# Gated latent cross-attention followed by a top-4 mixture of eight experts

A Trainium2 kernel in raw Bass, and a series of changes to it. Each change is traced through the code, then its result is given.

`program` builds an attention phase and then an expert phase that share `acc`, `ident` and `ffn_gate`. Attention runs `NQ` = 4 trips of `HQ` = 4 heads, and most of its matmuls use `three_pass` on high and low halves that the scalar, vector and gpsimd engines prepare. The expert phase routes each row to four of eight experts and loops over items of up to `CAP` = 512 rows: gpsimd gathers rows into `xg`, the tensor engine runs three layers with weight units streamed through `raw`, `w_hi` and `w_lo`, and gpsimd scatter-adds `y_sb` into the output. In each item the scalar, vector and tensor engines load a width number in `by_width` and branch to the code for that width. Counting semaphores such as `tables_ready`, `rows_stored`, `unit_lo` and `y_free` order the engines.

## The inputs

The reference program's inputs, by name, type and shape:

~~~text
x: float32 [8, 112, 512]
ctx_512: float32 [8, 375, 128]
g_xattn: float32 [1]
g_ffn: float32 [1]
L0_xattn_Wq: float32 [2048, 512]
L0_xattn_w_kc_q: float32 [16, 128, 384]
L0_xattn_w_kc_kv: float32 [16, 128, 128]
L0_xattn_W_qr: float32 [16, 384, 64]
L0_xattn_W_kr: float32 [16, 128, 64]
L0_xattn_Wo: float32 [512, 2048]
L0_ffn_router_w: float32 [512, 8]
L0_ffn_w1: float32 [8, 512, 1024]
L0_ffn_w2: float32 [8, 1024, 1024]
L0_ffn_w3: float32 [8, 1024, 512]
~~~

## The kernel

This version passes the check below. Parts that the changes do not touch are left out, as marked.

~~~python
from contextlib import ExitStack
import numpy as np
import concourse.bass as bass
from concourse import mybir
ALU = mybir.AluOpType
ACT = mybir.ActivationFunctionType
AX_X = mybir.AxisListType.X
F32 = mybir.dt.float32
F32R = mybir.dt.float32r
U32 = mybir.dt.uint32
P = 128
B, S, D = 8, 112, 512
L, DC = 375, 128
LC, LP = 3, 125
LE = 376
H, KH, DQ, R = 16, 128, 384, 64
HQ = 4
NQ = H // HQ
DK = D // P
QC = DQ // P
NC2 = 2
TC = B * S // NC2
EPS = 1e-5
def three_pass(mm, out, lhs_hi, lhs_lo, rhs_hi, rhs_lo, first, last):
    mm(out, lhs_hi, rhs_hi, start=first, stop=False)
    mm(out, lhs_hi, rhs_lo, start=False, stop=False)
    return mm(out, lhs_lo, rhs_hi, start=False, stop=last)
def build_attention(nc, io, keep):
    acc, ident, ffn_gate = keep["acc"], keep["ident"], keep["ffn_gate"]
    with ExitStack() as ctx:
        def sb(name, shape, dt=F32):
            return ctx.enter_context(nc.sbuf_tensor(name, shape, dt))
        def sem(name):
            return ctx.enter_context(nc.semaphore(name))
        def psum(name, shape):
            return ctx.enter_context(nc.psum_tensor(name, shape, F32))
# ... lines 37 to 65 left out
        xn = setup.enter_context(nc.sbuf_tensor("xn", [S, B, D], F32))
        kvr = setup.enter_context(nc.sbuf_tensor("kvr", [LP, B * LC, DC], F32))
        kv_raw = setup.enter_context(nc.sbuf_tensor("kv_raw", [LP, B * LC, DC], F32))
        kv_rot = setup.enter_context(nc.sbuf_tensor("kv_rot", [LP, B * LC, DC], F32))
        cos_k = setup.enter_context(nc.sbuf_tensor("cos_k", [LP, LC, DC], F32))
        sin_k = setup.enter_context(nc.sbuf_tensor("sin_k", [LP, LC, DC], F32))
# ... lines 72 to 81 left out
        qhk_hi = queries.enter_context(nc.sbuf_tensor("qhk_hi", [P, 2, TC], F32R))
        qhk_lo = queries.enter_context(nc.sbuf_tensor("qhk_lo", [P, 2, TC], F32R))
        roped = queries.enter_context(nc.sbuf_tensor("roped", [P, 2, QC, TC], F32))
        turned = queries.enter_context(nc.sbuf_tensor("turned", [P, 2, QC, TC], F32))
        g_mat = queries.enter_context(nc.sbuf_tensor("g_mat", [P, 2, QC, DC], F32))
# ... lines 87 to 144 left out
        def latent_bank(c, i):
            return (bank_b + bank_q + bank_b[0:1])[QC * c + i]
        def score_bank(b, hh):
            return bank_b[(HQ * b + hh + 1) % 3]
        ROPE = [(0, 1, 2), (3, 4, 5, 6, 7)]
        KV_ORDER = (3, 4, 5, 6, 0, 1, 2, 7)
# ... lines 151 to 159 left out
        def wait_roped(engine, b):
            kind = 0 if b in ROPE[0] else 1
            engine.wait_ge(kvr_ready[kind], ROPE[kind].index(b) + 1)
        block = ctx.enter_context(nc.Block())
        HEAD_DMAS = 6 * 16
        @block.sync
        def _(sp):
            def load_head(h, s):
                for dst, name in ((wq_raw, "wq"), (wc_raw, "wc"), (wqr, "wqr"), (wkr, "wkr"), (wkv, "wkv"), (wo, "wo")):
                    sp.dma_start(dst[:, s], io[name][h]).then_inc(head_loaded[s], 16)
            for c in range(4):
                sp.dma_start(acc[:, 2 * c:2 * c + 2, :], io["x"].rearrange("(b s) d -> s b d", s=S)[:, 2 * c:2 * c + 2, :]).then_inc(x_loaded[c], 16)
            sp.dma_start(gate_col[:], io["g_xattn"].partition_broadcast(P)).then_inc(gate_loaded, 16)
            sp.dma_start(ffn_gate[:], io["g_ffn"].partition_broadcast(P)).then_inc(gate_loaded, 16)
            sp.dma_start(cos_k[:], io["cos_k"]).then_inc(kv_loaded, 16)
            sp.dma_start(sin_k[:], io["sin_k"]).then_inc(kv_loaded, 16)
            sp.dma_start(kv_raw[:].rearrange("p (b c) d -> p b c d", c=LC),
                         io["ctx"].rearrange("b (c p) d -> p b c d", p=LP)).then_inc(kv_loaded, 16)
            sp.dma_start(ident[:], io["ident"]).then_inc(ident_loaded, 16)
            load_head(0, 0)
            sp.dma_start(cos_q[:], io["cos_q"]).then_inc(const_loaded, 16)
            sp.dma_start(sin_q[:], io["sin_q"]).then_inc(const_loaded, 16)
            load_head(1, 1)
            with sp.Fori(0, H // 2 - 1) as i:
                for s in range(2):
                    sp.wait_ge(w_ready, 2 * (2 * i + s) + 2)
                    sp.sem_inc(w_slot_free, 1)
                    sp.wait_ge(gm_done, 2 * i + s + 1)
                    load_head(2 * i + s + 2, s)
        @block.gpsimd
        def _(pool):
            pool.memset(kvT_hi[:, :, L:LE].bitcast(F32), 0.0).then_inc(pad_ready, 1)
            pool.memset(kvT_lo[:, :, L:LE].bitcast(F32), 0.0).then_inc(pad_ready, 1)
            def low_part(h, s):
                pool.wait_ge(w_hi_ready, 2 * h + 1)
                pool.tensor_tensor(wq_lo[:, s], wq_raw[:, s], wq_hi[:, s].bitcast(F32), ALU.subtract).then_inc(w_ready, 1)
                pool.wait_ge(w_hi_ready, 2 * h + 2)
                pool.tensor_tensor(wc_lo[:, s], wc_raw[:, s], wc_hi[:, s].bitcast(F32), ALU.subtract).then_inc(w_ready, 1)
            pool.wait_ge(kv_loaded, 48)
            rope_context(nc.gpsimd, 1)
            pool.wait_ge(const_loaded, 32)
            with pool.Fori(0, NQ) as j:
                low_part(HQ * j, 0)
                low_part(HQ * j + 1, 1)
                for k in range(HQ):
                    for c in range(2):
                        for i in range(QC):
                            pool.wait_ge(swap_ready, QC * (2 * (HQ * j + k) + c) + i + 1)
                            v = turned[:, c, i, :].rearrange("p (b s) -> p b s", s=S)
                            pool.tensor_tensor(v, v, sin_q[:, i:i + 1, :].to_broadcast([P, B // 2, S]), ALU.mult).then_inc(sine_ready, 1)
                    if k + 2 < HQ:
                        low_part(HQ * j + k + 2, k % 2)
                for b in range(B):
                    for hh in range(HQ):
                        pool.wait_ge(inv_ready, HQ * (B * j + b) + hh + 1)
                        pool.tensor_tensor(probs[:, hh, :], probs[:, hh, :], rinv[:, hh:hh + 1].to_broadcast([S, L]), ALU.mult).then_inc(prob_ready, 1)
        @block.scalar
        def _(act):
# ... lines 218 to 223 left out
            for n in range(B):
                act.wait_ge(setup_T, n + 1)
                nc.scalar.activation(xnT_hi[:, :, n * S:(n + 1) * S], bank_b[n % 3][:, 0:DK * S].rearrange("p (k s) -> p k s", k=DK),
                                     ACT.Copy).then_inc(setup_hi, 1)
            for n, b in enumerate(KV_ORDER, B):
                at = slice(LC * b, LC * (b + 1))
                wait_roped(act, b)
                nc.scalar.activation(kvr_hi[:, at, :], kvr[:, at, :], ACT.Copy).then_inc(kvr_hi_ready, 1)
                act.wait_ge(setup_T, n + 1)
                nc.scalar.activation(kvT_hi[:, b, 0:L], bank_b[n % 3][:, 0:L], ACT.Copy).then_inc(setup_hi, 1)
            with act.Fori(0, NQ) as j:
                def g_and_m(k):
# ... lines 236 to 239 left out
                    nc.scalar.activation(g_mat[:, k % 2, :, :], bank_g[0][:, 0:QC * DC].rearrange("p (c d) -> p c d", c=QC),
                                         ACT.Copy).then_inc(g_ready, 1)
                    nc.scalar.activation(m_hi[:, k, :], bank_m[:, :], ACT.Copy, scale=tanh_gate[:]).then_inc(m_hi_ready, 1)
                def q_high(k):
                    for c in range(2):
                        act.wait_ge(q_done, 2 * (HQ * j + k) + c + 1)
                        nc.scalar.activation(qhk_hi[:, c, :], bank_q[c][:, 0:TC], ACT.Copy).then_inc(q_hi_ready, 1)
                def u_high(k, c):
                    act.wait_ge(u_done, 2 * (HQ * j + k) + c + 1)
                    nc.scalar.activation(u_hi[:, k, c * TC:(c + 1) * TC], bank_g[1 - c][:, 0:TC], ACT.Copy).then_inc(u_hi_ready, 1)
                def exp(b, hh):
                    n = HQ * (B * j + b) + hh
# ... lines 252 to 256 left out
                def w_high(k):
                    t = k % 2
                    act.wait_ge(head_loaded[t], HEAD_DMAS * (2 * j + k // 2 + 1))
                    if k >= 2:
                        act.wait_ge(lat_done, 2 * QC * (HQ * j + k - 1))
                    nc.scalar.activation(wq_hi[:, t], wq_raw[:, t], ACT.Copy).then_inc(w_hi_ready, 1)
                    nc.scalar.activation(wc_hi[:, t], wc_raw[:, t], ACT.Copy).then_inc(w_hi_ready, 1)
                w_high(0)
                act.wait_ge(tanh_ready, 1)
# ... lines 266 to 268 left out
                for k in range(HQ):
                    h = HQ * j + k
                    half = P // 2
                    for c in range(2):
                        for i in range(QC):
# ... lines 274 to 277 left out
                            lat = latent_bank(c, i)
                            nc.scalar.activation(turned[0:half, c, i, :], lat[half:P, 0:TC], ACT.Copy).then_inc(swap_half, 1)
                            nc.scalar.activation(turned[half:P, c, i, :], lat[0:half, 0:TC], ACT.Copy).then_inc(swap_ready, 1)
                    if k + 1 < HQ:
                        g_and_m(k + 1)
# ... lines 283 to 293 left out
                def context_hi(b):
                    g = B * j + b
                    act.wait_ge(cx_done, g + 1)
                    if b >= 2:
                        act.wait_ge(o_done, g - 1)
                    nc.scalar.activation(cx_hi[:, b % 2, :], bank_m[:, 0:HQ * S], ACT.Copy).then_inc(cx_hi_ready, 1)
                for b in range(B):
                    g = B * j + b
                    for hh in range(HQ):
# ... lines 303 to 306 left out
                        nc.scalar.activation(pT_hi[:, b % 2, :, hh * S:(hh + 1) * S],
                                             bank_g[hh % 2][0:LP, 0:LC * S].rearrange("p (c s) -> p c s", c=LC), ACT.Copy).then_inc(pT_hi_ready, 1)
                        if b + 1 < B:
                            exp(b + 1, hh)
# ... lines 311 to 314 left out
        def _(dve):
# ... lines 316 to 326 left out
            for b in range(B):
                nc.vector.tensor_scalar(xn[:, b, :], acc[:, b, :], mean_var[:, b, 0:1], rstd[:, b:b + 1],
                                        ALU.subtract, ALU.mult).then_inc(xn_ready, 1)
            for n in range(B):
                dve.wait_ge(setup_hi, n + 1)
                nc.vector.tensor_tensor(xnT_lo[:, :, n * S:(n + 1) * S], bank_b[n % 3][:, 0:DK * S].rearrange("p (k s) -> p k s", k=DK),
                                        xnT_hi[:, :, n * S:(n + 1) * S].bitcast(F32), ALU.subtract).then_inc(setup_lo, 1)
            dve.wait_ge(kv_loaded, 48)
            rope_context(nc.vector, 0)
            for n, b in enumerate(KV_ORDER, B):
                dve.wait_ge(setup_hi, n + 1)
                nc.vector.tensor_tensor(kvT_lo[:, b, 0:L], bank_b[n % 3][:, 0:L], kvT_hi[:, b, 0:L].bitcast(F32),
                                        ALU.subtract).then_inc(setup_lo, 1)
            dve.wait_ge(kvr_hi_ready, B)
            for kind in range(2):
                dve.wait_ge(kvr_ready[kind], len(ROPE[kind]))
            nc.vector.tensor_tensor(kvr_lo[:], kvr[:], kvr_hi[:].bitcast(F32), ALU.subtract).then_inc(kvr_lo_ready, 1)
            dve.wait_ge(const_loaded, 32)
            dve.wait_ge(tanh_ready, 1)
            with dve.Fori(0, NQ) as j:
                def m_low(k):
                    dve.wait_ge(m_hi_ready, HQ * j + k + 1)
                    nc.vector.scalar_tensor_tensor(out=m_lo[:, k, :], in0=bank_m[:, :], scalar=tanh_gate[:], in1=m_hi[:, k, :].bitcast(F32),
                                                   op0=ALU.mult, op1=ALU.subtract).then_inc(m_ready, 1)
                def q_low(k):
                    for c in range(2):
                        dve.wait_ge(q_hi_ready, 2 * (HQ * j + k) + c + 1)
                        nc.vector.tensor_tensor(qhk_lo[:, c, :], bank_q[c][:, 0:TC], qhk_hi[:, c, :].bitcast(F32), ALU.subtract).then_inc(q_ready, 1)
                def cosine_part(k, c, i):
                    n = QC * (2 * (HQ * j + k) + c) + i
                    dve.wait_ge(swap_ready, n + 1)
                    nc.vector.tensor_tensor(roped[:, c, i, :].rearrange("p (b s) -> p b s", s=S),
                                            latent_bank(c, i)[:, 0:TC].rearrange("p (b s) -> p b s", s=S),
                                            cos_q[:, i:i + 1, :].to_broadcast([P, B // 2, S]), ALU.mult).then_inc(cosine_ready, 1)
                def add_sine(k, c, i):
                    n = QC * (2 * (HQ * j + k) + c) + i
                    dve.wait_ge(cosine_ready, n + 1)
                    dve.wait_ge(sine_ready, n + 1)
                    nc.vector.tensor_tensor(roped[:, c, i, :], roped[:, c, i, :], turned[:, c, i, :], ALU.add).then_inc(rope_ready, 1)
                def u_low(k, c):
                    dve.wait_ge(u_hi_ready, 2 * (HQ * j + k) + c + 1)
                    nc.vector.tensor_tensor(u_lo[:, k, c * TC:(c + 1) * TC], bank_g[1 - c][:, 0:TC], u_hi[:, k, c * TC:(c + 1) * TC].bitcast(F32),
                                            ALU.subtract).then_inc(u_ready, 1)
                def row_max(b, hh):
                    n = HQ * (B * j + b) + hh
                    dve.wait_ge(sc_done, n + 1)
                    nc.vector.tensor_reduce(nmax[:, hh:hh + 1], score_bank(b, hh)[0:S, 0:L], AX_X, ALU.max,
                                            negate=True).then_inc(max_ready, 1)
                def invert_sum(b, hh):
                    n = HQ * (B * j + b) + hh
                    dve.wait_ge(exp_ready, n + 1)
                    nc.vector.reciprocal(rinv[:, hh:hh + 1], rowsum[:, hh:hh + 1]).then_inc(inv_ready, 1)
                def accumulate(b):
                    g = B * j + b
                    dve.wait_ge(o_done, g + 1)
                    nc.vector.tensor_tensor(acc[:, b, :], bank_q[b % 2][0:S, :], acc[:, b, :], ALU.add).then_inc(acc_ready, 1)
                def context_lo(b):
                    dve.wait_ge(cx_hi_ready, B * j + b + 1)
                    nc.vector.tensor_tensor(cx_lo[:, b % 2, :], bank_m[:, 0:HQ * S], cx_hi[:, b % 2, :].bitcast(F32),
                                            ALU.subtract).then_inc(cx_ready, 1)
                m_low(0)
                q_low(0)
# ... lines 389 to 412 left out
                for b in range(B):
                    g = B * j + b
                    for hh in range(HQ):
# ... lines 416 to 419 left out
                        nc.vector.tensor_tensor(pT_lo[:, b % 2, :, hh * S:(hh + 1) * S],
                                                bank_g[hh % 2][0:LP, 0:LC * S].rearrange("p (c s) -> p c s", c=LC),
                                                pT_hi[:, b % 2, :, hh * S:(hh + 1) * S].bitcast(F32), ALU.subtract).then_inc(pT_ready, 1)
                        if b + 1 < B:
                            invert_sum(b + 1, hh)
# ... lines 425 to 530 left out
                def turn(b, hh):
                    n = HQ * (B * j + b) + hh
                    pe.wait_ge(prob_ready, n + 1)
                    if HQ * b + hh >= 2:
                        pe.wait_ge(pT_ready, n - 1)
                    for c in range(LC):
                        last = nc.tensor.transpose(bank_g[hh % 2][0:LP, c * S:(c + 1) * S], probs[:, hh, c * LP:(c + 1) * LP], ident[0:S, 0:S])
                    last.then_inc(pT_done, 1)
# ... lines 539 to 576 left out
                        attend(B - 1, hh)
                for hh in range(HQ):
                    project(B - 1, hh)
E = 8
TOPK = 4
FI = 1024
FK = FI // P
CAP = 512
BLK = CAP // P
WIDTHS = tuple(range(CAP - P, CAP + 1, 32))
MAXOVF = TOPK * B * S // (CAP + 1)
NI = E + MAXOVF
NIT = 16
UNIT = 1024
NU = 16
RAW = 4
HOT = 3
AHEAD = 4
RING = 8
ROWS = B * S + CAP
def build_experts(nc, io, out, keep):
    acc, ident, ffn_gate = keep["acc"], keep["ident"], keep["ffn_gate"]
    assert B * S <= CAP + WIDTHS[0]
    with ExitStack() as ctx:
        def sb(name, shape, dt=F32):
            return ctx.enter_context(nc.sbuf_tensor(name, shape, dt))
        def sem(name):
            return ctx.enter_context(nc.semaphore(name))
        def psum(name, shape):
            return ctx.enter_context(nc.psum_tensor(name, shape, F32))
        xn_rows = nc.dram_tensor("xn_rows", [ROWS, D], F32, kind="Internal").ap()
        sum_rows = out
        bank_h = [psum(f"bank_h{i}", [P, 512]) for i in range(3)]
        bank_y = [psum(f"bank_y{i}", [P, 512]) for i in range(BLK)]
        bank_t = psum("bank_t", [P, 512])
        raw = sb("raw", [P, RAW, UNIT])
        w_hi = sb("w_hi", [P, RING, UNIT], F32R)
        w_lo = sb("w_lo", [P, RING, UNIT], F32R)
        iota = sb("iota", [S, CAP])
        pad_row = sb("pad_row", [P, BLK])
        pos_tab = sb("pos_tab", [S, NIT, B])
        row_tab = sb("row_tab", [S, NIT, B, 4], F32R)
        experts = sb("experts", [1, NIT], mybir.dt.int32)
        width_no = sb("width_no", [1, NIT], mybir.dt.int32)
        n_items = sb("n_items", [1, 1], mybir.dt.int32)
        idx_next = sb("idx_next", [P, BLK], U32)
        idx = sb("idx", [P, BLK], U32)
        gate_next = sb("gate_next", [P, BLK])
        gate = sb("gate", [P, BLK])
        lists = sb("lists", [P, BLK, 4])
        row_f = sb("row_f", [P, BLK])
        routing = ExitStack()
        def rb(name, shape, dt=F32):
            return routing.enter_context(nc.sbuf_tensor(name, shape, dt))
# ... lines 631 to 654 left out
        gates = rb("gates", [S, B, E])
        posm = rb("posm", [S, B, E])
        count = rb("count", [P, E])
        ovf = rb("ovf", [P, E])
        ovf_pair = rb("ovf_pair", [P, E, E])
        ovf_at = rb("ovf_at", [P, E])
        n_ovf = rb("n_ovf", [P, 1])
        sel = rb("sel", [P, E, E])
        items_f = rb("items_f", [P, NIT])
        width_f = rb("width_f", [1, E])
        gate_ovf = rb("gate_ovf", [S, E, B])
        routing.close()
        onehot = sb("onehot", [S, HOT, CAP], F32R)
        xg = sb("xg", [P, BLK, D])
        xT_hi = sb("xT_hi", [P, DK, CAP], F32R)
        xT_lo = sb("xT_lo", [P, DK, CAP], F32R)
        h_full = sb("h_full", [P, 2, CAP])
        h_hi = [sb(f"h{i}_hi", [P, FK, CAP], F32R) for i in (1, 2)]
        h_lo = [sb(f"h{i}_lo", [P, FK, CAP], F32R) for i in (1, 2)]
# ... lines 674 to 713 left out
        def turn_bank(n, i):
            return bank_y[i] if isinstance(n, int) else bank_t
        block = ctx.enter_context(nc.Block())
        TURN_H = (14, 15)
        TURN_W = (12, 13)
        LAG = 2
        def unit_of(m):
            return m // 2 if m < FK else m - FK + 4
        def items_count(eng):
            eng.wait_ge(tables_ready, 2)
            return eng.value_load(n_items[0:1, 0:1], min_val=E, max_val=NI)
        def by_width(eng, w, layers):
            no = eng.value_load(width_no[0:1, bass.ds(w, 1)], min_val=0, max_val=len(WIDTHS) - 1)
            def choose(at):
                if at == 0:
                    layers(WIDTHS[0])
                    return
                with eng.If(no > at - 1):
                    layers(WIDTHS[at])
                with eng.Else():
                    choose(at - 1)
            choose(len(WIDTHS) - 1)
        @block.sync
        def _(sp):
            def load(e, u):
                sp.dma_start(raw[:, u % RAW, :], io["units"][bass.ds(e, 1), u].rearrange("e p n -> (e p) n")).then_inc(raw_loaded[u % RAW], 16)
            for dst, name in ((router, "router"), (before, "before"), (upper, "upper"), (ones, "ones"), (token_row, "token_row"),
                              (expert_id, "expert_id"), (pad_row, "pad_row")):
                sp.dma_start(dst[:], io[name]).then_inc(route_loaded, 16)
            sp.dma_start(iota[:], io["iota"].partition_broadcast(S)).then_inc(route_loaded, 16)
            for u in range(AHEAD):
                load(0, u)
            sp.dma_start(sum_rows[0:B * S, :].rearrange("(b s) d -> s b d", s=S), acc[:]).then_inc(rows_stored, 16)
            sp.wait_ge(zeros_ready, 2)
            for rows in (xn_rows, sum_rows):
                sp.dma_start(rows[B * S:ROWS, :].rearrange("(i p) d -> p i d", p=P), zeros[:].unsqueeze(1).to_broadcast([P, BLK, D])).then_inc(rows_stored, 16)
            sp.wait_ge(xn2_ready, B)
            sp.dma_start(xn_rows[0:B * S, :].rearrange("(b s) d -> s b d", s=S), xn2[:]).then_inc(rows_stored, 16)
            items = items_count(sp)
            with sp.Fori(0, items) as w:
                e = sp.value_load(experts[0:1, bass.ds(w, 1)], min_val=0, max_val=E - 1)
                for u in range(NU - AHEAD):
                    sp.wait_ge(unit_lo, NU * w + u + 1)
                    sp.sem_inc(load_begins, 1)
                    load(e, u + AHEAD)
                e = sp.value_load(experts[0:1, bass.ds(w + 1, 1)], min_val=0, max_val=E - 1)
                for u in range(NU - AHEAD, NU):
                    sp.wait_ge(unit_lo, NU * w + u + 1)
                    sp.sem_inc(load_begins, 1)
                    load(e, u + AHEAD - NU)
            sp.wait_ge(rows_stored, 64)
            sp.wait_ge(y_free, items + 1)
            sp.sem_inc(load_begins, 1)
        @block.gpsimd
        def _(pool):
            pool.memset(zeros[:], 0.0).then_inc(zeros_ready, 1)
            pool.memset(y_sb[:, BLK - 1, :], 0.0).then_inc(zeros_ready, 1)
            pool.sem_inc(y_free, 1)
            for u in range(AHEAD):
                pool.wait_ge(unit_hi, u + 1)
                pool.tensor_tensor(w_lo[:, u, :], raw[:, u, :], w_hi[:, u, :].bitcast(F32), ALU.subtract).then_inc(unit_lo, 1)
            pool.wait_ge(rows_stored, 64)
            def gather(n):
                pool.wait_ge(idx_ready, n + 1)
                pool.sem_inc(gather_begins, 1)
                for i in range(BLK):
                    pool.indirect_dma_start(xg[:, i, :], None, xn_rows, bass.IndirectOffsetOnAxis(ap=idx_next[:, i:i + 1], axis=0)).then_inc(gathered[i], 16)
            gather(0)
            items = items_count(pool)
            with pool.Fori(0, items) as w:
                gather(w + 1)
                pool.wait_ge(y_ready, BLK * w + BLK)
                pool.sem_inc(scatter_begins, 1)
                for i in range(BLK):
                    pool.indirect_dma_start(sum_rows, bass.IndirectOffsetOnAxis(ap=idx[:, i:i + 1], axis=0), y_sb[:, i, :], None,
                                            compute_op=ALU.add).then_inc(scattered, 16)
                pool.wait_ge(scattered, 16 * BLK * (w + 1))
                pool.sem_inc(y_free, 1)
        @block.scalar
        def _(act):
            act.wait_ge(eps2_ready, 1)
            for half in (slice(0, B // 2), slice(B // 2, B)):
                act.wait_ge(mv2_ready, half.stop)
                nc.scalar.activation(rstd[:, half], mean_var[:, half, 1], ACT.Sqrt, bias=eps_col[0:S]).then_inc(std2_ready, 1)
            def unit(w, u):
                act.wait_ge(raw_loaded[u % RAW], 16 * ((NU // RAW) * w + u // RAW + 1))
                if AHEAD <= u < RING - 1:
                    act.wait_ge(unit_used, (AHEAD - 1) * w + u - AHEAD + 1)
                elif u == RING - 1:
                    act.wait_ge(y_done, BLK * w + BLK)
                elif RING <= u < RING + 4:
                    act.wait_ge(h_done, 2 * FK * w + 2 * (u - RING) + 2)
                elif u >= RING + 4:
                    act.wait_ge(h_done, 2 * FK * w + FK + u - RING - 4 + 1)
                nc.scalar.activation(w_hi[:, u % RING, :], raw[:, u % RAW, :], ACT.Copy).then_inc(unit_hi, 1)
            def turned(n, i):
                act.wait_ge(xT_done, BLK * n + i + 1)
                nc.scalar.activation(xT_hi[:, :, i * P:(i + 1) * P], turn_bank(n, i)[:, :].rearrange("p (k s) -> p k s", k=DK), ACT.Copy).then_inc(xT_hi_ready, 1)
            for b in range(B):
                act.wait_ge(xn2T_done, b + 1)
                nc.scalar.activation(xn2T[:, :, b * S:(b + 1) * S], bank_h[b % 3][:, 0:DK * S].rearrange("p (k s) -> p k s", k=DK),
                                     ACT.Copy).then_inc(xn2T_ready, 1)
                if b % 2:
                    unit(0, b // 2)
            act.wait_ge(shifted_ready, 1)
            nc.scalar.activation(prob[:], prob[:], ACT.Exp).then_inc(exp2_ready, 1)
            for i in range(BLK):
                turned(0, i)
            items = items_count(act)
            with act.Fori(0, items) as w:
                def layers(width):
                    for m in range(2 * FK):
                        n = 2 * FK * w + m
                        act.wait_ge(h_done, n + 1)
                        if m >= 2:
                            act.wait_ge(h_ready, n - 1)
                        nc.scalar.activation(h_full[:, m % 2, 0:width], bank_h[m % 3][:, 0:width], ACT.Silu)
                        nc.scalar.activation(h_hi[m // FK][:, m % FK, 0:width], bank_h[m % 3][:, 0:width], ACT.Silu).then_inc(h_hi_ready, 1)
                        if m >= FK or m % 2:
                            unit(w, AHEAD + unit_of(m))
                        if m in TURN_H:
                            turned(w + 1, TURN_H.index(m))
                    for u in range(NU - 4, NU):
                        unit(w, AHEAD + u)
                        if u in TURN_W:
                            turned(w + 1, len(TURN_H) + TURN_W.index(u))
                    act.wait_ge(cur_ready, w + 1)
                    blocks = -(-width // P)
                    for i in range(blocks):
                        act.wait_ge(y_done, BLK * w + i + 1 + BLK)
                        if i == 0:
                            act.wait_ge(y_free, w + 1)
                        rows = min(P, width - i * P)
                        nc.scalar.activation(y_sb[0:rows, i, :], bank_y[i][0:rows, :], ACT.Copy,
                                             scale=gate[0:rows, i:i + 1]).then_inc(y_ready, 1 if i < blocks - 1 else BLK - i)
                by_width(act, w, layers)
        @block.vector
        def _(dve):
            v = nc.vector
            steps = [0]
            def then(ins):
                steps[0] += 1
                ins.then_inc(route_step, 1)
                dve.wait_ge(route_step, steps[0])
            v.memset(eps_col[:], EPS).then_inc(eps2_ready, 1)
            for h, half in enumerate((range(0, B // 2), range(B // 2, B))):
# ... lines 860 to 867 left out
                for b in half:
                    v.tensor_scalar(xn2[:, b, :], acc[:, b, :], mean_var[:, b, 0:1], rstd[:, b:b + 1], ALU.subtract, ALU.mult).then_inc(xn2_ready, 1)
            dve.wait_ge(route_loaded, 16 * 8)
            v.tensor_copy(upper_r[:], upper[:])
# ... lines 872 to 884 left out
            then(v.tensor_reduce(rank[:], pair[:], AX_X, ALU.add))
            v.tensor_scalar(mask_r[:], rank[:], float(TOPK), None, ALU.is_lt).then_inc(mask_ready, 1)
            then(v.tensor_scalar(mask[:], rank[:], float(TOPK), None, ALU.is_lt))
            then(v.tensor_reduce(lmax[:], logits[:], AX_X, ALU.max))
            v.tensor_tensor(prob[:], logits[:], lmax[:].unsqueeze(2).to_broadcast([S, B, E]), ALU.subtract).then_inc(shifted_ready, 1)
            dve.wait_ge(exp2_ready, 1)
            then(v.tensor_tensor(prob[:], prob[:], mask[:], ALU.mult))
# ... lines 892 to 904 left out
            def unit(w, u):
                dve.wait_ge(unit_hi, NU * w + u + 1)
                v.tensor_tensor(w_lo[:, u % RING, :], raw[:, u % RAW, :], w_hi[:, u % RING, :].bitcast(F32), ALU.subtract).then_inc(unit_lo, 1)
            def hot(n, b):
                dve.wait_ge(hot_used, B * n + b + 1)
                v.tensor_scalar(onehot[:, b % HOT, :], iota[:], pos_tab[:, bass.ds(n, 1), b], None, ALU.is_equal).then_inc(hot_ready, 1)
            def make_list(n):
                dve.wait_ge(hot_used, B * n + B + HOT)
                v.tensor_copy(lists[:], bank_t[:, 0:BLK * 4].rearrange("p (i c) -> p i c", c=4)).then_inc(list_step, 1)
                dve.wait_ge(list_step, 4 * n + 1)
                v.tensor_scalar(row_f[:], lists[:, :, 1], -1.0, 1.0, ALU.mult, ALU.add).then_inc(list_step, 1)
                dve.wait_ge(list_step, 4 * n + 2)
                v.tensor_tensor(row_f[:], row_f[:], pad_row[:], ALU.mult).then_inc(list_step, 1)
                dve.wait_ge(list_step, 4 * n + 3)
                v.tensor_tensor(idx_next[:], row_f[:], lists[:, :, 0], ALU.add).then_inc(idx_ready, 1)
                v.tensor_tensor(gate_next[:], lists[:, :, 2], lists[:, :, 3], ALU.add).then_inc(list_step, 1)
            def turned(n, i):
                dve.wait_ge(xT_hi_ready, BLK * n + i + 1)
                at = slice(i * P, (i + 1) * P)
                v.tensor_tensor(xT_lo[:, :, at], turn_bank(n, i)[:, :].rearrange("p (k s) -> p k s", k=DK), xT_hi[:, :, at].bitcast(F32),
                                ALU.subtract).then_inc(xT_ready, 1)
            dve.wait_ge(rows_stored, 64)
            for b in range(B):
                hot(0, b)
            make_list(0)
            then(v.tensor_scalar(ovf[:], count[:], float(CAP), None, ALU.is_gt))
            then(v.tensor_tensor(ovf_pair[0:S], before[:], ovf[0:S].unsqueeze(1).to_broadcast([S, E, E]), ALU.mult))
            then(v.tensor_reduce(ovf_at[0:S], ovf_pair[0:S], AX_X, ALU.add))
            then(v.tensor_tensor(sel[0:S], ovf_at[0:S].unsqueeze(1).to_broadcast([S, E, E]),
                                 expert_id[0:S].unsqueeze(2).to_broadcast([S, E, E]), ALU.is_equal))
            v.tensor_copy(items_f[0:S, 0:E], expert_id[0:S])
            then(v.tensor_tensor(sel[0:S], sel[0:S], ovf[0:S].unsqueeze(1).to_broadcast([S, E, E]), ALU.mult))
            pick = sel[0:S].unsqueeze(1).to_broadcast([S, B, E, E])
            v.tensor_tensor(pair[:], pick, posm[:].unsqueeze(2).to_broadcast([S, B, E, E]), ALU.mult)
            then(v.tensor_tensor(pair2[:], pick, gates[:].unsqueeze(2).to_broadcast([S, B, E, E]), ALU.mult))
            v.tensor_tensor(ovf_pair[0:S], sel[0:S], expert_id[0:S].unsqueeze(1).to_broadcast([S, E, E]), ALU.mult)
            v.tensor_reduce(n_ovf[:], ovf[:], AX_X, ALU.add)
            then(v.tensor_reduce(rank[:], pair[:], AX_X, ALU.add))
            v.tensor_reduce(items_f[0:S, E:2 * E], ovf_pair[0:S], AX_X, ALU.add)
            v.tensor_scalar(pos_tab[:, E:2 * E, :], rank[:].rearrange("s b q -> s q b"), -1.0 - CAP, None, ALU.add)
            then(v.tensor_scalar(n_items[:], n_ovf[0:1, :], float(E), None, ALU.add))
            v.tensor_copy(experts[:], items_f[0:1, :])
            then(v.tensor_reduce(gate_ovf[:].rearrange("s q b -> s b q"), pair2[:], AX_X, ALU.add))
            then(v.tensor_copy(row_tab[:, E:2 * E, :, 2], gate_ovf[:]))
            v.tensor_tensor(row_tab[:, E:2 * E, :, 3], gate_ovf[:], row_tab[:, E:2 * E, :, 2].bitcast(F32), ALU.subtract)
            v.tensor_scalar(width_no[:, E:NIT], count[0:1, :], 0.0, None, ALU.mult)
            then(v.tensor_scalar(width_f[:], count[0:1, :], float(WIDTHS[0]), None, ALU.is_gt))
            for width in WIDTHS[1:-1]:
                then(v.scalar_tensor_tensor(out=width_f[:], in0=count[0:1, :], scalar=float(width), in1=width_f[:], op0=ALU.is_gt, op1=ALU.add))
            v.tensor_copy(width_no[:, 0:E], width_f[:]).then_inc(tables_ready, 1)
            for i in range(BLK):
                turned(0, i)
            dve.wait_ge(unit_lo, AHEAD)
            items = items_count(dve)
            with dve.Fori(0, items) as w:
                def layers(width):
                    for m in range(2 * FK):
                        dve.wait_ge(h_hi_ready, 2 * FK * w + m + 1)
                        v.tensor_tensor(h_lo[m // FK][:, m % FK, 0:width], h_full[:, m % 2, 0:width], h_hi[m // FK][:, m % FK, 0:width].bitcast(F32),
                                        ALU.subtract).then_inc(h_ready, 1)
                        if m >= FK or m % 2:
                            unit(w, AHEAD + unit_of(m))
                        if m == FK // 2:
                            dve.wait_ge(y_free, w + 1)
                            dve.wait_ge(list_step, 4 * w + 4)
                            v.tensor_copy(idx[:], idx_next[:])
                            v.tensor_copy(gate[:], gate_next[:]).then_inc(cur_ready, 1)
                        if m < B:
                            hot(w + 1, m)
                        if m == B + LAG:
                            dve.wait_ge(cur_ready, w + 1)
                            make_list(w + 1)
                        if m in TURN_H:
                            turned(w + 1, TURN_H.index(m))
                    for u in range(NU - 4, NU):
                        unit(w, AHEAD + u)
                        if u in TURN_W:
                            turned(w + 1, len(TURN_H) + TURN_W.index(u))
                by_width(dve, w, layers)
        @block.tensor
        def _(pe):
            mm = nc.tensor.matmul
            def logits_of(b):
                pe.wait_ge(xn2T_ready, b + 1)
                for k in range(DK):
                    last = mm(bank_t[0:S, b * E:(b + 1) * E], xn2T[:, k, b * S:(b + 1) * S], router[:, k, :], start=(k == 0), stop=(k == DK - 1))
                return last
# ... lines 992 to 1012 left out
            def lists_of(n, b):
                pe.wait_ge(hot_ready, B * n + b + 1)
                for i in range(BLK):
                    last = mm(bank_t[:, 4 * i:4 * i + 4], onehot[:, b % HOT, i * P:(i + 1) * P],
                              row_tab[:, bass.ds(n, 1), b, :].rearrange("s o c -> s (o c)"),
                              start=(b == 0 and i == 0), stop=(b == B - 1), skip_group_check=True)
                last.then_inc(hot_used, 1)
            def turn(n, i):
                if i and turn_bank(n, i) is bank_t:
                    pe.wait_ge(xT_ready, BLK * n + i)
                pe.wait_ge(gathered[i], 16 * (n + 1))
                for k in range(DK):
                    last = nc.tensor.transpose(turn_bank(n, i)[:, k * P:(k + 1) * P], xg[:, i, k * P:(k + 1) * P], ident[:])
                last.then_inc(xT_done, 1)
            pe.wait_ge(tables_ready, 1)
            for b in range(B):
                lists_of(0, b)
# ... lines 1030 to 1032 left out
            with pe.Fori(0, items) as w:
                pe.wait_ge(xT_ready, BLK * w + BLK)
                def layers(width):
                    for m in range(2 * FK):
                        layer2 = m >= FK
                        n = 2 * FK * w + m
                        u = unit_of(m)
                        pe.wait_ge(unit_lo, NU * w + u + 1)
                        if m >= 3:
                            pe.wait_ge(h_ready, n - 2)
                        kk = FK if layer2 else DK
                        for k in range(kk):
                            if m == FK:
                                pe.wait_ge(h_ready, 2 * FK * w + k + 1)
                            at = slice(k * P, k * P + P) if layer2 else slice(k * 2 * P + (m % 2) * P, k * 2 * P + (m % 2) * P + P)
                            src_hi = h_hi[0][:, k, 0:width] if layer2 else xT_hi[:, k, 0:width]
                            src_lo = h_lo[0][:, k, 0:width] if layer2 else xT_lo[:, k, 0:width]
                            last = three_pass(mm, bank_h[m % 3][:, 0:width], w_hi[:, u % RING, at], w_lo[:, u % RING, at], src_hi, src_lo,
                                              k == 0, k == kk - 1)
                        last.then_inc(h_done, 1)
                        if LAG <= m < B + LAG:
                            lists_of(w + 1, m - LAG)
                        if m in TURN_H:
                            turn(w + 1, TURN_H.index(m))
                    blocks = -(-width // P)
                    for u in range(12, NU):
                        pe.wait_ge(unit_lo, NU * w + u + 1)
                        for i in range(blocks):
                            for c in range(2):
                                k = 2 * (u - 12) + c
                                if i == 0:
                                    pe.wait_ge(h_ready, 2 * FK * w + FK + k + 1)
                                at = slice(c * D, (c + 1) * D)
                                tok = slice(i * P, min((i + 1) * P, width))
                                last = three_pass(mm, bank_y[i][0:min(P, width - i * P), :], h_hi[1][:, k, tok], h_lo[1][:, k, tok], w_hi[:, u % RING, at], w_lo[:, u % RING, at],
                                                  k == 0, k == FK - 1)
                            if u == NU - 1:
                                last.then_inc(y_done, 1 if i < blocks - 1 else BLK - i)
                        if u < NU - 1:
                            last.then_inc(unit_used, 1)
                        if u in TURN_W:
                            turn(w + 1, len(TURN_H) + TURN_W.index(u))
                by_width(pe, w, layers)
def rope_tables(length, dim):
    inv = (np.float32(1.0) / np.float32(10000.0) ** (np.arange(0, dim, 2, dtype=np.float32) / np.float32(dim))).astype(np.float32)
    f = np.arange(length, dtype=np.float32)[:, None] * inv[None, :]
    return np.repeat(np.cos(f), 2, axis=-1), np.repeat(np.sin(f), 2, axis=-1)
def latent_order():
    lower = np.arange(DQ // 2).reshape(QC, P // 2)
    return np.concatenate([lower, lower + DQ // 2], axis=1).reshape(-1)
# ... lines 1083 to 1116 left out
def program(nc, io, out):
    with nc.sbuf_tensor("acc", [S, B, D], F32) as acc, nc.sbuf_tensor("ident", [P, P], F32) as ident, \
            nc.sbuf_tensor("ffn_gate", [P, 1], F32) as ffn_gate:
        keep = {"acc": acc, "ident": ident, "ffn_gate": ffn_gate}
        build_attention(nc, io, keep)
        build_experts(nc, io, out, keep)
def kernel(**inputs):
# ... lines 1124 to 1128 left out
    for name, a in (layouts(x) | constants()).items():
        arrays["in_" + name] = np.ascontiguousarray(a)
        io[name] = nc.dram_tensor("in_" + name, a.shape, F32, kind="ExternalInput").ap()
    out = nc.dram_tensor("out_x", [ROWS, D], F32, kind="ExternalOutput").ap()
# ... lines 1133 to 1136 left out
~~~

## The check

Each version is built for the chip and then run in the instruction-level simulator with its race detector on. The run must end, and the outputs must be finite and agree with the reference within bounds. A version can fail by a data race (a PSUM bank conflict among them), a semaphore race, a deadlock, NaN or inf, wrong values, a read of memory that it has not written, or a refusal by the build. The simulator fills memory that was never written with NaN and refuses most reads of bytes that still belong to an earlier tile.

## Change 1, to the kernel above

~~~diff
--- before.py
+++ after.py
@@ -583,7 +583,7 @@
 FK = FI // P
 CAP = 512
 BLK = CAP // P
-WIDTHS = tuple(range(CAP - P, CAP + 1, 32))
+NARROW = CAP - P // 2
 MAXOVF = TOPK * B * S // (CAP + 1)
 NI = E + MAXOVF
 NIT = 16
@@ -596,7 +596,7 @@
 ROWS = B * S + CAP
 def build_experts(nc, io, out, keep):
     acc, ident, ffn_gate = keep["acc"], keep["ident"], keep["ffn_gate"]
-    assert B * S <= CAP + WIDTHS[0]
+    assert B * S <= CAP + NARROW
     with ExitStack() as ctx:
         def sb(name, shape, dt=F32):
             return ctx.enter_context(nc.sbuf_tensor(name, shape, dt))
@@ -617,7 +617,7 @@
         pos_tab = sb("pos_tab", [S, NIT, B])
         row_tab = sb("row_tab", [S, NIT, B, 4], F32R)
         experts = sb("experts", [1, NIT], mybir.dt.int32)
-        width_no = sb("width_no", [1, NIT], mybir.dt.int32)
+        wide = sb("wide", [1, NIT], mybir.dt.int32)
         n_items = sb("n_items", [1, 1], mybir.dt.int32)
         idx_next = sb("idx_next", [P, BLK], U32)
         idx = sb("idx", [P, BLK], U32)
@@ -661,7 +661,6 @@
         n_ovf = rb("n_ovf", [P, 1])
         sel = rb("sel", [P, E, E])
         items_f = rb("items_f", [P, NIT])
-        width_f = rb("width_f", [1, E])
         gate_ovf = rb("gate_ovf", [S, E, B])
         routing.close()
         onehot = sb("onehot", [S, HOT, CAP], F32R)
@@ -723,16 +722,11 @@
             eng.wait_ge(tables_ready, 2)
             return eng.value_load(n_items[0:1, 0:1], min_val=E, max_val=NI)
         def by_width(eng, w, layers):
-            no = eng.value_load(width_no[0:1, bass.ds(w, 1)], min_val=0, max_val=len(WIDTHS) - 1)
-            def choose(at):
-                if at == 0:
-                    layers(WIDTHS[0])
-                    return
-                with eng.If(no > at - 1):
-                    layers(WIDTHS[at])
-                with eng.Else():
-                    choose(at - 1)
-            choose(len(WIDTHS) - 1)
+            is_wide = eng.value_load(wide[0:1, bass.ds(w, 1)], min_val=0, max_val=1)
+            with eng.If(is_wide > 0):
+                layers(CAP)
+            with eng.Else():
+                layers(NARROW)
         @block.sync
         def _(sp):
             def load(e, u):
@@ -838,14 +832,12 @@
                         if u in TURN_W:
                             turned(w + 1, len(TURN_H) + TURN_W.index(u))
                     act.wait_ge(cur_ready, w + 1)
-                    blocks = -(-width // P)
-                    for i in range(blocks):
+                    for i in range(BLK):
                         act.wait_ge(y_done, BLK * w + i + 1 + BLK)
                         if i == 0:
                             act.wait_ge(y_free, w + 1)
                         rows = min(P, width - i * P)
-                        nc.scalar.activation(y_sb[0:rows, i, :], bank_y[i][0:rows, :], ACT.Copy,
-                                             scale=gate[0:rows, i:i + 1]).then_inc(y_ready, 1 if i < blocks - 1 else BLK - i)
+                        nc.scalar.activation(y_sb[0:rows, i, :], bank_y[i][0:rows, :], ACT.Copy, scale=gate[0:rows, i:i + 1]).then_inc(y_ready, 1)
                 by_width(act, w, layers)
         @block.vector
         def _(dve):
@@ -927,6 +919,8 @@
             for b in range(B):
                 hot(0, b)
             make_list(0)
+            v.tensor_scalar(wide[:, 0:E], count[0:1, :], float(NARROW), None, ALU.is_gt)
+            v.tensor_scalar(wide[:, E:NIT], count[0:1, :], 0.0, None, ALU.mult)
             then(v.tensor_scalar(ovf[:], count[:], float(CAP), None, ALU.is_gt))
             then(v.tensor_tensor(ovf_pair[0:S], before[:], ovf[0:S].unsqueeze(1).to_broadcast([S, E, E]), ALU.mult))
             then(v.tensor_reduce(ovf_at[0:S], ovf_pair[0:S], AX_X, ALU.add))
@@ -946,12 +940,7 @@
             v.tensor_copy(experts[:], items_f[0:1, :])
             then(v.tensor_reduce(gate_ovf[:].rearrange("s q b -> s b q"), pair2[:], AX_X, ALU.add))
             then(v.tensor_copy(row_tab[:, E:2 * E, :, 2], gate_ovf[:]))
-            v.tensor_tensor(row_tab[:, E:2 * E, :, 3], gate_ovf[:], row_tab[:, E:2 * E, :, 2].bitcast(F32), ALU.subtract)
-            v.tensor_scalar(width_no[:, E:NIT], count[0:1, :], 0.0, None, ALU.mult)
-            then(v.tensor_scalar(width_f[:], count[0:1, :], float(WIDTHS[0]), None, ALU.is_gt))
-            for width in WIDTHS[1:-1]:
-                then(v.scalar_tensor_tensor(out=width_f[:], in0=count[0:1, :], scalar=float(width), in1=width_f[:], op0=ALU.is_gt, op1=ALU.add))
-            v.tensor_copy(width_no[:, 0:E], width_f[:]).then_inc(tables_ready, 1)
+            v.tensor_tensor(row_tab[:, E:2 * E, :, 3], gate_ovf[:], row_tab[:, E:2 * E, :, 2].bitcast(F32), ALU.subtract).then_inc(tables_ready, 1)
             for i in range(BLK):
                 turned(0, i)
             dve.wait_ge(unit_lo, AHEAD)
@@ -1054,10 +1043,9 @@
                             lists_of(w + 1, m - LAG)
                         if m in TURN_H:
                             turn(w + 1, TURN_H.index(m))
-                    blocks = -(-width // P)
                     for u in range(12, NU):
                         pe.wait_ge(unit_lo, NU * w + u + 1)
-                        for i in range(blocks):
+                        for i in range(BLK):
                             for c in range(2):
                                 k = 2 * (u - 12) + c
                                 if i == 0:
@@ -1067,7 +1055,7 @@
                                 last = three_pass(mm, bank_y[i][0:min(P, width - i * P), :], h_hi[1][:, k, tok], h_lo[1][:, k, tok], w_hi[:, u % RING, at], w_lo[:, u % RING, at],
                                                   k == 0, k == FK - 1)
                             if u == NU - 1:
-                                last.then_inc(y_done, 1 if i < blocks - 1 else BLK - i)
+                                last.then_inc(y_done, 1)
                         if u < NU - 1:
                             last.then_inc(unit_used, 1)
                         if u in TURN_W:
~~~

The change replaces the five item widths and `width_no` with a two-way flag `wide`, choosing `CAP` or `NARROW`, and always runs `BLK` output blocks. Two things are to be checked: whether both writes to `wide` have landed before `tables_ready` lets `by_width` load it, and whether every `y_sb` row that the scatter reads after a `NARROW` item holds finite data.

`wide[:, 0:E]` and `wide[:, E:NIT]` cover 8 + 8 = 16 elements, and `w` stays below `NI` = 8 + 3584 // 513 = 14. Both writes precede the `ovf` comparison on the vector queue, and ten `then` waits separate them from the `row_tab` subtraction that carries `tables_ready`. The Trainium skill's page "VectorE: DVE Perf Modes" says that a semaphore or one intervening DVE op removes a stale read on the same engine; here ten later ops, each waited for, stand between the writes and the increment. The scalar and vector engines load after `tables_ready` 2. The tensor engine first needs `xT_ready` 4, signalled by `turned(0, i)` later on that vector queue. Every load finds its element written.

`NARROW` = 448 gives blocks of 128, 128, 128 and 64 rows, so the scalar engine skips rows 64 to 127 of block 3, while the scatter reads `y_sb[:, i, :]` whole. Those rows hold the memset's 0.0 or an earlier `CAP` item's finite output, and `make_list` gives their empty list slots the index from `pad_row`. The memset completes first: the zero stores wait for `zeros_ready` 2, and gpsimd's first gather waits for `rows_stored` 64, four DMAs of 16. Four activations meet the scatter's wait of `BLK * w + BLK`.

Verdict: it passes the check.

Result: the version passed the check.

## Change 2, to the kernel above

~~~diff
--- before.py
+++ after.py
@@ -946,12 +946,7 @@
             v.tensor_copy(experts[:], items_f[0:1, :])
             then(v.tensor_reduce(gate_ovf[:].rearrange("s q b -> s b q"), pair2[:], AX_X, ALU.add))
             then(v.tensor_copy(row_tab[:, E:2 * E, :, 2], gate_ovf[:]))
-            v.tensor_tensor(row_tab[:, E:2 * E, :, 3], gate_ovf[:], row_tab[:, E:2 * E, :, 2].bitcast(F32), ALU.subtract)
-            v.tensor_scalar(width_no[:, E:NIT], count[0:1, :], 0.0, None, ALU.mult)
-            then(v.tensor_scalar(width_f[:], count[0:1, :], float(WIDTHS[0]), None, ALU.is_gt))
-            for width in WIDTHS[1:-1]:
-                then(v.scalar_tensor_tensor(out=width_f[:], in0=count[0:1, :], scalar=float(width), in1=width_f[:], op0=ALU.is_gt, op1=ALU.add))
-            v.tensor_copy(width_no[:, 0:E], width_f[:]).then_inc(tables_ready, 1)
+            v.tensor_tensor(row_tab[:, E:2 * E, :, 3], gate_ovf[:], row_tab[:, E:2 * E, :, 2].bitcast(F32), ALU.subtract).then_inc(tables_ready, 1)
             for i in range(BLK):
                 turned(0, i)
             dve.wait_ge(unit_lo, AHEAD)
~~~

The change removes the instructions that compute `width_f` and write `width_no`, and moves the second `tables_ready` increment to the last write of `row_tab`. Two things are to be checked: whether the `experts`, `n_items` and `row_tab` writes are complete when `tables_ready` reaches 2, and whether every `width_no` element that `by_width` loads has been written by then.

`v.tensor_copy(experts[:], items_f[0:1, :])` and the `n_items` write both stand before two `then` calls, on `gate_ovf` and on `row_tab[:, E:2 * E, :, 2]`. Each `then` makes the vector engine wait for that instruction's completion. The `tables_ready` increment now sits on the write of `row_tab[:, E:2 * E, :, 3]` itself. The three tables are therefore complete when the count reaches 2, and the first place holds.

The removed lines wrote `width_no[:, E:NIT]` and `width_no[:, 0:E]`, which is 8 + 8, all 16 elements. The buffer keeps its allocation and its reader, `no = eng.value_load(width_no[0:1, bass.ds(w, 1)], min_val=0, max_val=len(WIDTHS) - 1)`. That load runs on the scalar, vector and tensor engines in trip `w` = 0, ahead of any `eng.If`. `tables_ready` lets the engines reach it but stands for no write of `width_no`.

The attention buffers were released before `build_experts` allocated this one, so element 0 is either never written or an earlier tensor's bytes. The check refuses both, and a chip would branch on leftover bits.

Verdict: it reads memory that it has not written, or goes out of bounds.

Result: the version read memory that it had not written, or went out of bounds.

~~~text
RuntimeError: Attempt to read data for sbuf tensor width_no (id: 64) accessed memory that's potentially conflicting with
  - wc_raw (line 32, 
~~~

## Change 3, on top of change 1

~~~diff
--- before.py
+++ after.py
@@ -761,7 +761,6 @@
         @block.gpsimd
         def _(pool):
             pool.memset(zeros[:], 0.0).then_inc(zeros_ready, 1)
-            pool.memset(y_sb[:, BLK - 1, :], 0.0).then_inc(zeros_ready, 1)
             pool.sem_inc(y_free, 1)
             for u in range(AHEAD):
                 pool.wait_ge(unit_hi, u + 1)
~~~

The change removes the gpsimd memset of `y_sb[:, BLK - 1, :]` together with the `zeros_ready` increment attached to it. Two things are to be checked: whether every row of `y_sb` that the scatter reads has been written before it, also after a `NARROW` item, and whether `zeros_ready` reaches the value that the sync engine waits for.

With `NARROW` = 448 the scalar engine writes `y_sb[0:rows, i, :]` with `rows` = 64 in block 3, while the scatter reads all 128 rows of `y_sb[:, i, :]`. The removed memset gave rows 64 to 127 their first contents, so a narrow first item would scatter unwritten rows. That scatter lies inside gpsimd's `Fori`, behind `pool.wait_ge(rows_stored, 64)`, so this fault is not the first one met.

`zeros_ready` receives 1 from `pool.memset(zeros[:], 0.0).then_inc(zeros_ready, 1)`, and the second increment went with the removed line. The sync engine stops at `sp.wait_ge(zeros_ready, 2)` with the count at 1. Of the DMAs that raise `rows_stored`, it has issued only the `acc` store ahead of that wait, worth 16; the two zero stores and the `xn2` store, 48 more, stand behind it.

Gpsimd and the vector engine then wait for `rows_stored` 64 with 16 present. The vector engine never reaches `hot(0, 0)`, so the tensor engine waits for `hot_ready` 1, and the scalar engine waits for `xT_done` 1 in `turned(0, 0)`. None of these can raise `zeros_ready`, so all five engines stand still.

Verdict: it deadlocks.

Result: the version deadlocked.

~~~text
DeadlockException: Deadlock detected!
simulate(): machine quiescent with 44 timeline(s) still parked — deadlock:
  core 0 I-3053: parked on SemWait { wait: SyncWait { sync_type: semaphore, id: 161, ant_name: Some("zeros_ready"), wait_mode: sem_ge_imm, wait_value: Some(2), wait_reg: None }, receive_overhead_ns: 0 }
  core 0 I-3269: parked on SemWait { wait: SyncWait { sync_type: semaphore, id: 160, ant_name: Some("rows_stored"), wait_mode: sem_ge_imm, wait_value: Some(64), wait_reg: None }, receive_overhead_ns: 8 }
  core 0 I-3373: parked on SemWait { wait: SyncWait { sync_type: semaphore, id: 193, ant_name: Some("xT_done"), wait_mode: sem_ge_imm, wait_value: Some(1), wait_reg: None }, receive_overhead_ns: 8 }
[cut]
~~~
